# A change to a kernel

A Trainium2 kernel in raw Bass. Each change is traced through the code before it is run; then its result is given, and at the end why.

## The inputs

The reference program's inputs, by name, type and shape:

~~~text
x: float32 [2048, 256]
adj: int32 [2048, 2048]
L0_gnn_x2: float32 [2048, 256]
L0_gnn_v: float32 [2048, 256]
L1_gnn_in_W: float32 [256, 256]
L1_gnn_in_b: float32 [256]
L1_gnn_out_W: float32 [256, 256]
L1_gnn_out_b: float32 [256]
L1_gnn_r_W: float32 [256, 768]
L1_gnn_r_b: float32 [256]
L1_gnn_z_W: float32 [256, 768]
L1_gnn_z_b: float32 [256]
L1_gnn_h_W: float32 [256, 768]
L1_gnn_h_b: float32 [256]
L1_gnn_o1_W: float32 [256, 256]
L1_gnn_o1_b: float32 [256]
L1_gnn_o2_W: float32 [256, 256]
L1_gnn_o2_b: float32 [256]
L2_gnn_W_self: float32 [256, 256]
L2_gnn_b_self: float32 [256]
L2_gnn_W_nb: float32 [256, 256]
L2_gnn_b_nb: float32 [256]
L2_gnn_W_comb: float32 [512, 256]
L2_gnn_b_comb: float32 [256]
L3_gnn_WQ: float32 [256, 256]
L3_gnn_WK: float32 [256, 256]
L3_gnn_WV: float32 [256, 256]
L3_gnn_we: float32 [1, 32]
L3_gnn_be: float32 [1]
~~~

## The kernel

This version passes the check below. Parts that the changes do not touch are left out, as marked.

~~~python
from contextlib import ExitStack
import concourse.bass as bass
from concourse import mybir
ALU = mybir.AluOpType
ACT = mybir.ActivationFunctionType
F32 = mybir.dt.float32
F16 = mybir.dt.float16
BF16 = mybir.dt.bfloat16
I32 = mybir.dt.int32
AX_X = mybir.AxisListType.X
P = 128
N = 2048
D = 256
H = 8
HD = D // H
NT = N // P
DC = D // P
CW = 512
NC = N // CW
STEPS = 5
GATES = 3
EPS = 1e-5
BIG = 2.0 ** 100
STATE_SCALE = 1024.0
def split_halves(nc, eng, hi, lo, src, scale, hi_done):
    nc.vector.tensor_scalar(hi, src, scale, None, ALU.mult).then_inc(hi_done[0], 1)
    hi_done[1] += 1
    eng.wait_ge(hi_done[0], hi_done[1])
    return nc.vector.scalar_tensor_tensor(lo, src, scale, hi, ALU.mult, ALU.subtract)
HG = P // HD
def stack_head(queue, h, stack, hi, lo, order, done):
    fc, r = divmod(h, HG)
    for g, half in enumerate(order):
        queue.dma_start(stack[g * HD:(g + 1) * HD, h, :],
                        (hi, lo)[half][r * HD:(r + 1) * HD, fc, :]).then_inc(done, 16)
    return 16 * len(order)
Q_ORDER = (0, 0, 1, 1)
K_ORDER = (0, 1, 0, 1)
def masked_attention(nc, name, qs, ks, vs, X, adj_in, adj, hard, scale, out_scale, score_bias,
                     hot=None, stacks=(), x_rows=None):
    adj_tiles = adj.rearrange("(t p) n -> t p n", p=P)
    PAIRS = NT // 2
    UNITS = 2 * H
    LAST = PAIRS - 1
    TW = 1024 if hard else 512
    TC = N // TW
    SC = 2
    SW = N // SC
    NB = 4
    CREDIT = 2 * SC * H
    BANKS = [0, 1] if hard else [0, 1, 2, 0, 1, 2, 0, 2]
    EARLY = 2 if hard else 3
    OB = 2 if hard else 1
    low = -2.0 ** 60 if hard else -BIG
    PT = F16 if hard else F32
    with ExitStack() as ctx:
        def sb(n, shape, dt):
            return ctx.enter_context(nc.sbuf_tensor(name + n, shape, dt))
        def sem(n):
            return ctx.enter_context(nc.semaphore(name + n))
        mask = sb("mask", [P, 2, N], F32)
        S = sb("S", [P, NB, N], F32)
        pt_hi = sb("pt_hi", [P, 2, N], F16)
        pt_lo = None if hard else sb("pt_lo", [P, 2, N], F16)
        mn = sb("mn", [P, NB, SC], F32)
        sums = sb("sums", [P, 2, H], F32)
# ... lines 67 to 72 stand in the diff
        ps_O = ctx.enter_context(nc.psum_tensor(name + "psO", [P, OB, H, 2 * HD], F32))
        adj_landed = [sem(f"adj_landed{b}") for b in range(2)]
        adj_used = sem("adj_used")
        scores_ready = sem("scores_ready")
        masked = sem("masked")
# ... lines 78 to 84 stand in the diff
        o_used = sem("o_used")
        ident_ready = sem("ident_ready")
        unbiased = sem("unbiased") if hard else None
        first_mask = sem("first_mask")
        stack_landed = [sem(f"stack_landed{h}") for h in range(1, H)] if stacks else []
        x_landed = sem("x_landed")
        passed_dve = sem("passed_dve")
        passed_pool = sem("passed_pool")
        tail = sem("tail")
        block = ctx.enter_context(nc.Block())
        def spot(i, j):
            return UNITS * i + j, j, j % H, 2 * i + j // H
        def bank(b, c):
# ... lines 98 to 103 stand in the diff
            prologue()
            slot(0, 0)
            slot(0, 1)
            with eng.Fori(0, LAST) as i:
                for j in range(2, UNITS + 2):
                    slot(i, j)
            for j in range(2, UNITS + 2):
                slot(LAST, j)
        def previous(i, j, n):
            return not isinstance(i, int) or 0 <= UNITS * i + j - n < UNITS * PAIRS
        @block.sync
        def _(sp):
            if stacks:
                for h in range(1, H):
                    for stack in stacks:
                        stack_head(sp, h, *stack, stack_landed[h - 1])
            if x_rows is not None:
                for landed in stack_landed:
                    sp.wait_ge(landed, 16 * 4 * len(stacks))
                sp.dma_start(X[:], x_rows).then_inc(x_landed, 16)
            with sp.Fori(1, PAIRS) as i:
                for b in range(2):
                    sp.wait_ge(adj_used, 2 * i + b - 1)
                    sp.dma_start(adj_in[:, b, :],
                                 adj_tiles[bass.ds(2 * i + b, 1)].rearrange("o p n -> (o p) n")
                                 ).then_inc(adj_landed[b], 16)
        @block.gpsimd
        def _(pool):
            pool.memset(ident[:], 0.0).then_inc(ident_ready, 1)
# ... lines 133 to 159 stand in the diff
                u, b, h, q = spot(i, j)
                if stacks and 0 < j < H and chunks[0] == 0 and (not isinstance(i, int) or i == 0):
                    pe.wait_ge(stack_landed[h - 1], 16 * 4 * len(stacks))
                for c in chunks:
                    pe.wait_ge(masked, CREDIT - SC + SC * u + c + 1)
                    for k in range(SW // CW):
                        col = c * SW + k * CW
                        last = nc.tensor.matmul(ps_S[:, c, k * CW:(k + 1) * CW],
                                                qs[:, h, bass.ds(q * P, P)] if not isinstance(q, int)
                                                else qs[:, h, q * P:(q + 1) * P],
                                                ks[:, h, col:col + CW], start=True, stop=True)
                    last.then_inc(scores_ready, 1)
            def flip(i, j, c):
                u, b, h, q = spot(i, j)
# ... lines 174 to 183 stand in the diff
                last.then_inc(transposed, 1)
            def weigh(i, j):
                u, b, h, q = spot(i, j)
                if hard:
# ... lines 188 to 194 stand in the diff
                for t in range(NT):
                    for half in halves:
                        last = nc.tensor.matmul(ps_O[:, (j // H) % OB, h, :], half[:, b % 2, t * P:(t + 1) * P],
                                                vs[:, t, h, :], start=(t == 0 and half is pt_hi),
                                                stop=(t == NT - 1 and half is halves[-1]))
                last.then_inc(pv_done, 1)
            def slot(i, j):
                if valid(i, j):
                    for c in range(EARLY):
                        flip(i, j, c)
                if valid(i, j + 2):
                    scores(i, j + 2, [1])
                if previous(i, j, 1):
                    weigh(i, j - 1)
                if valid(i, j):
                    for c in range(EARLY, TC):
                        flip(i, j, c)
                if valid(i, j + 3):
                    scores(i, j + 3, [0])
            def prologue():
                pe.sem_inc(transposed, NB * TC)
                pe.sem_inc(pv_done, 2)
                pe.wait_ge(ident_ready, 2)
                for j in range(2):
                    scores(0, j, [0, 1])
                scores(0, 2, [0])
            run(pe, prologue, slot)
        @block.scalar
        def _(act):
            def exponent(i, j):
                u, b, h, q = spot(i, j)
                at = b % NB
                act.wait_ge(masked, CREDIT + SC * (u + 1))
                if hard:
                    act.wait_ge(transposed, TC * (u + 1))
                    nc.scalar.activation(hot[:, at, :], S[:, at, :], ACT.Exp, bias=mn[:, at, 1:2],
                                         scale=-1.0).then_inc(probs_ready, 1)
                else:
                    nc.scalar.activation(S[:, at, :], S[:, at, :], ACT.Exp, bias=mn[:, at, 1:2], scale=-1.0,
                                         accum_out=sums[:, (j // H) % 2, h:h + 1]).then_inc(probs_ready, 1)
            def high(i, j, c):
                u, b, h, q = spot(i, j)
                act.wait_ge(transposed, NB * TC + TC * u + c + 1)
                if c == 0:
# ... lines 239 to 244 stand in the diff
                nc.scalar.activation(o_low[:, (j // H) % 2, :, :], ps_O[:, (j // H) % OB, :, HD:2 * HD], ACT.Copy
                                     ).then_inc(olow_ready, 1)
            def slot(i, j):
# ... lines 248 to 253 stand in the diff
                    high(i, j, 0 if hard else TC - 1)
                if previous(i, j, 1) and (j - 1) % H == H - 1:
                    low_out(i, j - 1)
            def prologue():
# ... lines 258 to 263 stand in the diff
        def _(dve):
            def mask_chunk(i, j, c):
                u, b, h, q = spot(i, j)
                if h == 0 and c == 0:
                    dve.wait_ge(adj_used, q + 1)
                if c == 0:
                    if hard:
                        dve.wait_ge(probs_ready, u + 1)
                    else:
                        dve.wait_ge(transposed, TC * (u + 1))
                if c:
                    dve.wait_ge(masked, CREDIT + SC * u + c)
                dve.wait_ge(scores_ready, SC * u + c + 1)
                dve.sem_inc(passed_dve, 1)
                cols = slice(c * SW, (c + 1) * SW)
                nc.vector.tensor_tensor_reduce(S[:, b % NB, cols], ps_S[:, c, :], mask[:, (j // H) % 2, cols], -scale,
                                               mn[:, b % NB, 0:1] if c else -scale * low / 2 if hard else 3.0e38,
                                               ALU.add, ALU.min, accum_out=mn[:, b % NB, c:c + 1]).then_inc(masked, 1)
            def take_half(i, j):
                u, b, h, q = spot(i, j)
                dve.wait_ge(transposed, NB * TC + TC * (u + 1))
                dve.wait_ge(pv_done, u + 1)
                nc.vector.tensor_copy(pt_hi[:, b % 2, TW:2 * TW], ps_T[:, bank(b, 1)[0], :]).then_inc(half_read[1], 1)
            def low_half(i, j, c):
                u, b, h, q = spot(i, j)
                cols = slice(c * TW, (c + 1) * TW)
                dve.wait_ge(hi_ready, TC * u + c + 1)
                nc.vector.tensor_tensor(pt_lo[:, b % 2, cols], ps_T[:, bank(b, c)[0], :], pt_hi[:, b % 2, cols],
                                        ALU.subtract).then_inc(banks_used, 1)
            def add_halves(i, j):
                u, b, h, q = spot(i, j)
                at = (j // H) % 2
                dve.wait_ge(olow_ready, q + 1)
                nc.vector.tensor_tensor(o_sum[:, at], ps_O[:, (j // H) % OB, :, 0:HD], o_low[:, at], ALU.add
                                        ).then_inc(o_used, 1)
                if not hard:
                    nc.vector.reciprocal(rinv[:, at, :], sums[:, at, :]).then_inc(tail, 1)
            def normalise(i, j):
                u, b, h, q = spot(i, j)
                at = (j // H) % 2
                dve.wait_ge(tail, 2 * q + 1)
                dve.wait_ge(o_used, OB + q + 1)
                nc.vector.tensor_tensor(o_sum[:, at], o_sum[:, at],
                                        rinv[:, at, :].rearrange("p (h o) -> p h o", o=1).broadcast_to([P, H, HD]),
                                        ALU.mult).then_inc(tail, 1)
            def add_to_x(i, j):
                u, b, h, q = spot(i, j)
                at = (j // H) % 2
                if hard:
                    dve.wait_ge(o_used, OB + q + 1)
                else:
                    dve.wait_ge(tail, 2 * q + 2)
                if x_rows is not None:
                    dve.wait_ge(x_landed, 16)
                xq = X[:, q, :] if isinstance(q, int) else X[:, bass.ds(q, 1), :].rearrange("p o d -> p (o d)")
                nc.vector.scalar_tensor_tensor(xq, o_sum[:, at].rearrange("p h d -> p (h d)"), out_scale, xq,
                                               ALU.mult, ALU.add)
            def slot(i, j):
                ending = previous(i, j, 2) and (j - 2) % H == H - 1
                if valid(i, j + 2):
                    mask_chunk(i, j + 2, 0)
# ... lines 325 to 331 stand in the diff
                if ending and not hard:
                    normalise(i, j - 2)
                if valid(i, j + 2):
                    mask_chunk(i, j + 2, 1)
                if not hard and valid(i, j):
                    low_half(i, j, 2)
                    low_half(i, j, 3)
                if ending:
                    add_to_x(i, j - 2)
            def prologue():
                dve.sem_inc(masked, CREDIT)
# ... lines 343 to 349 stand in the diff
                    first.then_inc(unbiased, 1)
                    dve.wait_ge(unbiased, 1)
                    first = nc.vector.tensor_scalar(mask[:, 0, :], mask[:, 0, :], score_bias, None, ALU.add)
                first.then_inc(first_mask, 1)
                dve.wait_ge(first_mask, 1)
                for j in range(2):
                    for c in range(SC):
                        mask_chunk(0, j, c)
            run(dve, prologue, slot)
def layer_norm(nc, name, X, ident=None, XT=None, halves=None, saved=None, beside=None, update=None):
    SAVES = 4
    PART = NT // SAVES
    with ExitStack() as ctx:
        def sb(n, shape, dt):
            return ctx.enter_context(nc.sbuf_tensor(name + n, shape, dt))
        def sem(n):
            return ctx.enter_context(nc.semaphore(name + n))
        stats = sb("stats", [P, NT, 6], F32)
        mean_var = sb("mean_var", [P, NT, 2], F32)
        eps = sb("eps", [P, 1], F32)
        std = sb("std", [P, NT], F32)
        rstd = sb("rstd", [P, NT], F32)
        if update is not None:
            jobs, func, bias, YT = update
            ps_y = ctx.enter_context(nc.psum_tensor(name + "ps_y", [P, 4, CW], F32))
            ps_back = ctx.enter_context(nc.psum_tensor(name + "ps_back", [P, 2, 2, D], F32))
            y_made = sem("y_made")
            y_ready = sem("y_ready")
            y_back = sem("y_back")
            x_updated = sem("x_updated")
        stats_done = sem("stats_done")
        moments_done = sem("moments_done")
        std_done = sem("std_done")
        rstd_done = sem("rstd_done")
        eps_done = sem("eps_done")
        normed = sem("normed")
        if XT is not None:
            ps = ctx.enter_context(nc.psum_tensor(name + "ps", [P, 2, CW], F32))
            flipped = sem("flipped")
            read = sem("read")
            hi_done = sem("hi_done")
        if saved is not None:
            written = sem("written")
        block = ctx.enter_context(nc.Block())
        groups = [(fc, c) for c in range(NC) for fc in range(DC)]
        @block.sync
        def _(sp):
            if beside is not None:
                beside.load(sp)
            if saved is not None:
                for k in range(SAVES):
                    tiles = slice(k * PART, (k + 1) * PART)
                    sp.wait_ge(normed, (k + 1) * PART)
                    sp.dma_start(saved[:, tiles, :], X[:, tiles, :]).then_inc(written, 16)
                sp.wait_ge(written, 16 * SAVES)
        @block.tensor
        def _(pe):
            def back(c):
                for n in range(2 * c, 2 * c + 2):
                    pe.wait_ge(y_ready, DC * (c + 1))
                    if n >= 2:
                        pe.wait_ge(x_updated, n - 1)
                    for k in range(2):
                        t = 2 * n + k
                        for fc in range(DC):
                            last = nc.tensor.transpose(ps_back[:, n % 2, k, fc * P:(fc + 1) * P],
                                                       YT[:, fc, t * P:(t + 1) * P], ident[:])
                    last.then_inc(y_back, 1)
            if update is not None:
                for c in range(NC):
                    for oc in range(DC):
                        n = c * DC + oc
                        if n >= 4:
                            pe.wait_ge(y_ready, n - 3)
                        for k, (W, src) in enumerate(jobs):
                            for kc in range(DC):
                                last = nc.tensor.matmul(ps_y[:, n % 4, :], W[:, kc, oc * P:(oc + 1) * P],
                                                        src[:, kc, c * CW:(c + 1) * CW], start=(k == 0 and kc == 0),
                                                        stop=(k == len(jobs) - 1 and kc == DC - 1))
                        last.then_inc(y_made, 1)
                    if c >= 1:
                        back(c - 1)
                back(NC - 1)
            if XT is not None:
                for n, (fc, c) in enumerate(groups):
# ... lines 435 to 437 left out
                    for k in range(CW // P):
                        last = nc.tensor.transpose(ps[:, n % 2, k * P:(k + 1) * P],
                                                   X[:, c * (CW // P) + k, fc * P:(fc + 1) * P], ident[:])
                    last.then_inc(flipped, 1)
# ... lines 442 to 444 left out
        def _(act):
            if update is not None:
                for n in range(NC * DC):
                    c, oc = divmod(n, DC)
# ... lines 449 to 454 left out
            if XT is not None:
                for n, (fc, c) in enumerate(groups):
                    act.wait_ge(flipped, n + 1)
                    nc.scalar.activation(XT[:, fc, c * CW:(c + 1) * CW], ps[:, n % 2, :], ACT.Copy
# ... lines 459 to 462 left out
        def _(dve):
# ... lines 464 to 468 left out
            for n in range(NT // 2):
                pair = slice(2 * n, 2 * n + 2)
                if update is not None:
                    dve.wait_ge(y_back, n + 1)
                    nc.vector.tensor_tensor(X[:, pair, :], ps_back[:, n % 2], X[:, pair, :], ALU.add
# ... lines 474 to 485 left out
            for t in range(NT):
                nc.vector.tensor_scalar(X[:, t, :], X[:, t, :], mean_var[:, t, 0:1], rstd[:, t:t + 1],
                                        ALU.subtract, ALU.mult).then_inc(normed, 1)
            if halves is not None:
                dve.wait_ge(normed, NT)
                nc.vector.tensor_scalar(halves[:, :, 0, :], X[:, :, :], STATE_SCALE, None, ALU.mult
                                        ).then_inc(hi_done, 1)
                dve.wait_ge(hi_done, 1)
                nc.vector.scalar_tensor_tensor(halves[:, :, 1, :], X[:, :, :], STATE_SCALE, halves[:, :, 0, :],
                                               ALU.mult, ALU.subtract)
            if beside is not None:
                beside.degree_parts(dve)
class GatedWeights:
    EACH = GATES * D // 2
    def __init__(self, nc, ctx, ins, G, cparts, gate_bias, sel):
        def sb(n, shape, dt):
            return ctx.enter_context(nc.sbuf_tensor("gw_" + n, shape, dt))
        def sem(n):
            return ctx.enter_context(nc.semaphore("gw_" + n))
        self.nc, self.ins, self.G, self.cparts, self.gate_bias, self.sel = nc, ins, G, cparts, gate_bias, sel
        self.W = [sb("W0", [P, DC, D], F32), sb("W1", [P, DC, D], F32)]
        self.part = sb("part", [P, 2 * DC, GATES, D], F32)
# ... lines 508 to 511 left out
        self.ps = ctx.enter_context(nc.psum_tensor("gw_ps", [P, 2, 2, CW], F32))
        self.psc = ctx.enter_context(nc.psum_tensor("gw_psc", [6, 2, CW], F32))
# ... lines 514 to 520 left out
    def load(self, sp):
# ... lines 522 to 526 left out
        for g, n in enumerate("rzh"):
            w = ins[n + "WT"]
            sp.dma_start(self.part[:, :, g, :], w[0:2 * D, :].rearrange("(c p) f -> p c f", p=P)
# ... lines 530 to 533 left out
    def products(self, pe):
        nc, EACH = self.nc, self.EACH
        pflat = self.part[:].rearrange("p c g f -> p c (g f)")
        pe.wait_ge(self.landed, 16 * self.loads)
        pe.wait_ge(self.chain, 2)
        for half in range(2):
            for s in range(2):
                for kc in range(DC):
                    last = nc.tensor.matmul(self.psc[:, half, 0:EACH], self.bcol[:, s, kc, :],
                                            pflat[:, s * DC + kc, half * EACH:(half + 1) * EACH],
                                            start=(s == 0 and kc == 0), stop=(s == 1 and kc == DC - 1))
        last.then_inc(self.cmade, 1)
        for n in range(2 * DC):
            s, fc = divmod(n, DC)
            if n >= 2:
                pe.wait_ge(self.taken, n - 1)
            for half in range(2):
                for kc in range(DC):
                    last = nc.tensor.matmul(self.ps[:, n % 2, half, 0:EACH], self.W[s][:, kc, fc * P:(fc + 1) * P],
                                            pflat[:, s * DC + kc, half * EACH:(half + 1) * EACH],
                                            start=(kc == 0), stop=(kc == DC - 1))
            last.then_inc(self.made, 1)
    def copies(self, act):
        Gflat = self.G[:].rearrange("p c g f -> p c (g f)")
        for n in range(2 * DC):
            act.wait_ge(self.made, n + 1)
            self.nc.scalar.activation(Gflat[:, n, :].rearrange("p (a e) -> p a e", a=2),
                                      self.ps[:, n % 2, :, 0:self.EACH], ACT.Copy).then_inc(self.taken, 1)
# ... lines 562 to 574 left out
    def degree_parts(self, dve):
# ... lines 576 to 579 left out
        link(nc.vector.tensor_tensor(c_all[:], c_all[:], piece[:, 0, :], ALU.subtract))
        link(nc.vector.tensor_copy(piece[:, 1, :], c_all[:]))
        link(nc.vector.tensor_tensor(piece[:, 2, :], c_all[:], piece[:, 1, :], ALU.subtract))
        link(nc.vector.tensor_scalar(c_all[:], piece[:, 0, :], sel[:, 0:1], None, ALU.mult))
        for k in (1, 2):
            link(nc.vector.scalar_tensor_tensor(c_all[:], piece[:, k, :], sel[:, k:k + 1], c_all[:],
                                                ALU.mult, ALU.add))
        nc.vector.tensor_copy(self.cparts[:], c_all[:])
def soft_inputs(nc, xT, x2T, v, adj, adj_in, ks_stack, qs_stack, vs, in_scale):
    with ExitStack() as ctx:
        def sb(n, shape, dt):
            return ctx.enter_context(nc.sbuf_tensor("si_" + n, shape, dt))
        def sem(n):
            return ctx.enter_context(nc.semaphore("si_" + n))
        raw = [sb(f"raw{n}", [P, DC, N], F32) for n in range(2)]
        raw_v = sb("raw_v", [P, NT * H, HD], F32)
        landed = [[sem(f"landed{n}_{fc}") for fc in range(DC)] for n in range(2)]
        v_landed = sem("v_landed")
        adj_landed = sem("adj_landed")
# ... lines 599 to 604 left out
        def _(sp):
# ... lines 606 to 608 left out
            sp.dma_start(raw_v[:].rearrange("p (t h) d -> p t (h d)", h=H),
# ... lines 610 to 614 left out
            for b in range(2):
                sp.dma_start(adj_in[:, b, :], adj[b * P:(b + 1) * P, :]).then_inc(adj_landed, 16)
            sp.wait_ge(stacked, total)
            sp.wait_ge(adj_landed, 32)
# ... lines 619 to 628 left out
def build_adjacency(nc, adj, stage, A, AT, halves, kept, deg_rows, ident16):
    TPC = CW // P
    GROUP = P // NC
    TBANKS = 3
    with ExitStack() as ctx:
        row_sum = ctx.enter_context(nc.sbuf_tensor("ba_row_sum", [P, NT], F32))
        row_cols = ctx.enter_context(nc.sbuf_tensor("ba_row_cols", [P, NT, P], F16))
        ones_cols = ctx.enter_context(nc.sbuf_tensor("ba_ones_cols", [P, NC, P], F16))
        ps_T = ctx.enter_context(nc.psum_tensor("ba_ps", [P, TBANKS, 8 * P], F16))
        ps_deg = ctx.enter_context(nc.psum_tensor("ba_deg", [P, CW], F32))
# ... lines 639 to 654 left out
        def _(act):
            for t in range(NT):
                act.wait_ge(landed[t % 2], 16 * (t // 2 + 1))
                nc.scalar.activation(A[:, t, :], stage[:, t % 2, :], ACT.Copy, accum_out=row_sum[:, t:t + 1]
                                     ).then_inc(cast, 1)
        @block.tensor
        def _(pe):
            pe.wait_ge(cols_ready, 1)
            for t in range(NT):
                pe.wait_ge(cast, t + 1)
                for g in range(2):
# ... lines 666 to 668 left out
                    for k in range(8):
                        last = nc.tensor.transpose(ps_T[:, n % TBANKS, k * P:(k + 1) * P],
                                                   A[:, t, (8 * g + k) * P:(8 * g + k + 1) * P], ident16[:])
                    last.then_inc(flipped, 1)
# ... lines 673 to 683 left out
                for c in range(NC):
                    last = nc.tensor.matmul(ps_deg[:], ones_cols[:, c, :], A[:, t, c * CW:(c + 1) * CW],
                                            start=(t == 0 and c == 0), stop=(t == NT - 1 and c == NC - 1))
            last.then_inc(summed, 1)
        @block.vector
        def _(dve):
# ... lines 690 to 695 left out
            for t in range(NT):
                at = t // TPC * GROUP
                dve.wait_ge(cast, t + 1)
                nc.vector.tensor_copy(row_cols[:, t, at:at + 3], row_sum[:, t:t + 1].broadcast_to([P, 3])
                                      ).then_inc(cols_ready, 1)
                for g in range(2):
                    n = 2 * t + g
                    dve.wait_ge(flipped, n + 1)
                    nc.vector.tensor_copy(AT[:, 8 * g:8 * g + 8, t * P:(t + 1) * P],
                                          ps_T[:, n % TBANKS, :].rearrange("p (k i) -> p k i", i=P)
# ... lines 706 to 709 left out
def gated_steps(nc, A, AT, ST, halves, G, cparts, deg_rows, gate_bias, ident, work, kept):
    with ExitStack() as ctx:
        def sb(n, shape, dt):
            return ctx.enter_context(nc.sbuf_tensor("gs_" + n, shape, dt))
        def sem(n):
            return ctx.enter_context(nc.semaphore("gs_" + n))
# ... lines 716 to 723 left out
        ps_T = kept[:, DC:2 * DC, :]
# ... lines 725 to 737 left out
        TB = NT // 2
        TC = TB // NC
        LATE = list(range(TB - TC, TB))
        EARLY = list(range(TB - TC))
        READY_TILES = 2 * len(EARLY)
        def steps(eng, chunk):
            for c in range(NC):
                chunk(0, c, c, False, c == NC - 1)
            with eng.Fori(1, STEPS) as s:
                chunk(s, 0, s * NC, True, False)
                with eng.Fori(1, NC - 1) as c:
# ... lines 749 to 752 left out
        def summed_before(s, c, m):
            return kept[:, c * DC + m - DC, :] if isinstance(s, int) and c < 2 and m >= DC else None
        def columns(c):
            return slice(c * CW, (c + 1) * CW) if isinstance(c, int) else bass.ds(c * CW, CW)
        @block.tensor
        def _(pe):
            pe.sem_inc(gate_read, 2)
            pe.sem_inc(gate_ready, 1)
            def flip(s, banks, late):
                for x, b in enumerate(banks):
                    k = turn(s, late, x)
                    pe.wait_ge(lo_done, k + 1)
                    for i in range(2):
                        for fc in range(DC):
                            at, t = (i * DC + fc) * P, 2 * b + i
                            last = nc.tensor.transpose(ps_T[:, b % 2, at:at + P], ST[:, fc, t * P:(t + 1) * P],
                                                       ident[:])
                    last.then_inc(flipped, 1)
            def chunk(s, c, n, first, last_chunk):
# ... lines 772 to 774 left out
                for m in range(MB):
# ... lines 776 to 778 left out
                    for t in range(NT):
# ... lines 780 to 783 left out
                        for half in range(2):
                            last = nc.tensor.matmul(ps_msg[m], halves[:, t, half, fc * P:(fc + 1) * P],
                                                    src[:, t, columns(c)], start=(t == 0 and half == 0),
                                                    stop=(t == NT - 1 and half == 1))
                    last.then_inc(summed, 1)
                for g in range(GATES):
# ... lines 790 to 792 left out
                    for oc in range(DC):
                        k = g * DC + oc
                        pe.wait_ge(gate_read, GB * n + k + 1)
                        pe.sem_inc(passed_pe, 1)
                        out = ps_gate[:, k % 2, :]
                        cols = slice(oc * P, (oc + 1) * P)
                        nc.tensor.matmul(out, cparts[:, g * D + oc * P:g * D + (oc + 1) * P],
                                         deg_rows[:, columns(c)], start=True, stop=False)
                        if g < 2:
                            for kc in range(DC):
                                nc.tensor.matmul(out, G[:, 2 * DC + kc, g, cols], ST[:, kc, columns(c)],
                                                 start=False, stop=False)
                        for m in range(MB):
                            pe.wait_ge(msg_ready, 1 + MB * n + m + 1)
                            last = nc.tensor.matmul(out, G[:, m, g, cols], msg[:, m, :], start=False,
                                                    stop=(g < 2 and m == MB - 1))
                        if g == 2:
                            pe.wait_ge(rs_ready, DC * (n + 1))
                            for kc in range(DC):
                                last = nc.tensor.matmul(out, G[:, 2 * DC + kc, g, cols], r[:, kc, :],
                                                        start=False, stop=(kc == DC - 1))
                        last.then_inc(gate_ready, 1)
            steps(pe, chunk)
        @block.scalar
        def _(act):
            act.sem_inc(msg_ready, 1)
            def high(s, banks, late):
                for x, b in enumerate(banks):
                    act.wait_ge(flipped, turn(s, late, x) + 1)
                    nc.scalar.activation(halves[:, 2 * b:2 * b + 2, 0, :],
                                         ps_T[:, b % 2, :].rearrange("p (k f) -> p k f", k=2), ACT.Copy,
                                         scale=STATE_SCALE).then_inc(hi_done, 1)
            def chunk(s, c, n, first, last_chunk):
                if first:
                    high(s, LATE, True)
                for m in range(MB):
# ... lines 829 to 831 left out
                    else:
                        act.sem_inc(summed, 1)
                    if m == 0:
                        act.wait_ge(gate_ready, 1 + GB * n)
                    nc.scalar.activation(msg[:, m, :], ps_msg[m] if before is None else before, ACT.Copy, scale=1.0 / STATE_SCALE
# ... lines 837 to 848 left out
        def _(dve):
            dve.sem_inc(delta, 1)
            dve.sem_inc(lo_done, 2)
            def low_half(s, banks, late):
                for x, b in enumerate(banks):
                    dve.wait_ge(hi_done, turn(s, late, x) + 1)
                    nc.vector.scalar_tensor_tensor(halves[:, 2 * b:2 * b + 2, 1, :],
                                                   ps_T[:, b % 2, :].rearrange("p (k f) -> p k f", k=2), STATE_SCALE,
                                                   halves[:, 2 * b:2 * b + 2, 0, :], ALU.mult, ALU.subtract
                                                   ).then_inc(lo_done, 1)
            def chunk(s, c, n, first, last_chunk):
                if first:
                    low_half(s, LATE, True)
                st = ST[:, :, columns(c)]
                for oc in range(DC):
                    dve.wait_ge(gate_read, 2 + GB * n + oc + 1)
                    nc.vector.tensor_tensor(r[:, oc, :], r[:, oc, :], ST[:, oc, columns(c)], ALU.mult
                                            ).then_inc(rs_ready, 1)
                if last_chunk:
                    low_half(s, EARLY, False)
                dve.wait_ge(gate_read, 2 + GB * (n + 1))
                nc.vector.tensor_tensor(cand[:], cand[:], st, ALU.subtract).then_inc(delta, 1)
                dve.wait_ge(delta, 1 + 3 * n + 1)
                nc.vector.tensor_tensor(cand[:], cand[:], z, ALU.mult).then_inc(delta, 1)
# ... lines 873 to 875 left out
def feature_matmul(nc, name, YT, jobs, funcs, beside=()):
    func, bias = funcs
    with ExitStack() as ctx:
        ps = ctx.enter_context(nc.psum_tensor(name + "ps", [P, 4, CW], F32))
# ... lines 880 to 892 left out
        def _(pe):
            for n, (c, oc) in enumerate(banks):
                if n >= 4:
                    pe.wait_ge(read, n - 3)
                for k, (W, XT) in enumerate(jobs):
                    for kc in range(DC):
                        last = nc.tensor.matmul(ps[:, n % 4, :], W[:, kc, oc * P:(oc + 1) * P],
                                                XT[:, kc, c * CW:(c + 1) * CW], start=(k == 0 and kc == 0),
                                                stop=(k == len(jobs) - 1 and kc == DC - 1))
                last.then_inc(made, 1)
# ... lines 903 to 908 left out
class MeanWeights:
    def __init__(self, nc, ctx, srcs, Wx, Wa, bias):
        def sb(n, shape, dt):
            return ctx.enter_context(nc.sbuf_tensor("mw_" + n, shape, dt))
# ... lines 913 to 917 left out
        self.ps = ctx.enter_context(nc.psum_tensor("mw_ps", [P, 2, DC, D], F32))
        self.psb = ctx.enter_context(nc.psum_tensor("mw_psb", [P, DC], F32))
# ... lines 920 to 928 left out
    def products(self, pe):
# ... lines 930 to 936 left out
        for oc in range(DC):
            for s in range(2):
                for kc in range(DC):
                    last = nc.tensor.matmul(self.psb[:, oc:oc + 1], C[:, s * DC + kc, oc * P:(oc + 1) * P],
                                            self.b[:, s, kc:kc + 1], start=(s == 0 and kc == 0),
                                            stop=(s == 1 and kc == DC - 1))
        last.then_inc(self.made, 1)
# ... lines 944 to 950 left out
def mean_neighbours(nc, AT, halves, agg, deg_rows, ones16, weights):
    with ExitStack() as ctx:
        rdeg = ctx.enter_context(nc.sbuf_tensor("mn_rdeg", [P, 2, CW], F32))
        top = ctx.enter_context(nc.sbuf_tensor("mn_top", [P, 2, CW], F32))
        ps = ctx.enter_context(nc.psum_tensor("mn_ps", [P, 2, DC, CW], F32))
        ps_deg = ctx.enter_context(nc.psum_tensor("mn_ps_deg", [P, CW], F32))
# ... lines 957 to 966 left out
        def _(pe):
            for c in range(NC):
                cols = slice(c * CW, (c + 1) * CW)
                if c >= 1:
                    pe.wait_ge(chain, 2 * c - 1)
                nc.tensor.matmul(ps_deg[:], ones16[0:1, :], deg_rows[0:1, cols], start=True, stop=True
# ... lines 973 to 975 left out
                for fc in range(DC):
                    for t in range(NT):
                        for half in range(2):
                            last = nc.tensor.matmul(ps[:, c % 2, fc, :], halves[:, t, half, fc * P:(fc + 1) * P],
                                                    AT[:, t, cols], start=(t == 0 and half == 0),
                                                    stop=(t == NT - 1 and half == 1))
                    last.then_inc(made, 1)
# ... lines 983 to 985 left out
        def _(dve):
            for c in range(NC):
                dve.wait_ge(degrees, c + 1)
                nc.vector.tensor_scalar(top[:, c % 2, :], ps_deg[:], 1.0, STATE_SCALE, ALU.max, ALU.mult
# ... lines 990 to 993 left out
                for fc in range(DC):
                    dve.wait_ge(made, DC * c + fc + 1)
                    nc.vector.tensor_tensor(agg[:, fc, c * CW:(c + 1) * CW], ps[:, c % 2, fc, :], rdeg[:, c % 2, :],
                                            ALU.mult).then_inc(read, 1)
                if c == 1:
                    mean_weights.copies(dve)
def hard_inputs(nc, XT, adj, adj_in, WQT, WKT, WVT, we, be, qs, ks, vs, score_bias, q_scale, k_scale, v_scale):
    SCALING = float(HD) ** -0.5
    with ExitStack() as ctx:
        def sb(n, shape, dt):
            return ctx.enter_context(nc.sbuf_tensor("hi_" + n, shape, dt))
        def sem(n):
            return ctx.enter_context(nc.semaphore("hi_" + n))
        W = [sb(f"W{n}", [P, DC, D], F32) for n in range(3)]
        full = [sb(f"full{n}", [P, DC, N], F32) for n in range(2)]
        hi = [sb(f"hi{n}", [P, DC, N], F16) for n in range(2)]
        lo = [sb(f"lo{n}", [P, DC, N], F16) for n in range(2)]
# ... lines 1011 to 1013 left out
        ps = ctx.enter_context(nc.psum_tensor("hi_ps", [P, 4, CW], F32))
        psv = ctx.enter_context(nc.psum_tensor("hi_psv", [P, 2, CW], F32))
# ... lines 1016 to 1027 left out
        EACH = NC * DC
# ... lines 1029 to 1031 left out
        def _(sp):
# ... lines 1033 to 1038 left out
            for b in range(2):
                sp.dma_start(adj_in[:, b, :], adj[b * P:(b + 1) * P, :]).then_inc(stacked, 16)
# ... lines 1041 to 1048 left out
        def _(pe):
            def project(ms):
                for m in ms:
# ... lines 1052 to 1054 left out
                    for kc in range(DC):
                        last = nc.tensor.matmul(ps[:, m % 4, :], W[n][:, kc, oc * P:(oc + 1) * P],
                                                XT[:, kc, c * CW:(c + 1) * CW], start=(kc == 0),
                                                stop=(kc == DC - 1))
                    last.then_inc(made, 1)
            def values(ts):
                for t in ts:
                    if t >= 2:
                        pe.wait_ge(vread, t - 1)
                    for kc in range(DC):
                        last = nc.tensor.matmul(psv[:, t % 2, 0:D], XT[:, kc, t * P:(t + 1) * P], W[2][:, kc, :],
                                                start=(kc == 0), stop=(kc == DC - 1))
                    last.then_inc(vmade, 1)
# ... lines 1068 to 1073 left out
        def _(act):
            act.wait_ge(consts, 1)
            for m, (n, oc, c) in enumerate(banks):
                act.wait_ge(made, m + 1)
                cols = slice(c * CW, (c + 1) * CW)
                nc.scalar.activation(full[n][:, oc, cols], ps[:, m % 4, :], ACT.Identity,
# ... lines 1080 to 1082 left out
                nc.scalar.activation(hi[n][:, oc, cols], full[n][:, oc, cols], ACT.Copy).then_inc(high_done, 1)
        @block.vector
        def _(dve):
            def low(ms):
                for m in ms:
                    n, oc, c = banks[m]
                    cols = slice(c * CW, (c + 1) * CW)
                    dve.wait_ge(high_done, m + 1)
                    nc.vector.tensor_tensor(lo[n][:, oc, cols], full[n][:, oc, cols], hi[n][:, oc, cols],
                                            ALU.subtract).then_inc(halves_done, 1)
            def values(ts):
                for t in ts:
                    dve.wait_ge(vmade, t + 1)
                    pv = psv[:, t % 2, 0:D].rearrange("p (h d) -> p h d", h=H)
# ... lines 1097 to 1100 left out
            nc.vector.tensor_scalar(score_bias[:], be_raw[:], q_scale * k_scale, None, ALU.mult)
            nc.vector.tensor_scalar(we_col[:, 1:2], we_col[:, 0:1], k_scale, None, ALU.mult).then_inc(consts, 1)
            low(range(EACH))
            values(range(V_FIRST))
            low(range(EACH, 2 * EACH))
# ... lines 1106 to 1115 left out
def resnorm_kernel(nc, ins, out, spill):
    rows = "(t p) d -> p t d"
    ctx = ExitStack()
    with ctx:
        def sb(scope, name, shape, dt):
            return scope.enter_context(nc.sbuf_tensor(name, shape, dt))
# ... lines 1122 to 1130 left out
        G = sb(ctx, "G", [P, 3 * DC, GATES, D], F32)
        side = G[:].rearrange("p c g f -> p (c g f)")[:, 0:DC * N]
# ... lines 1133 to 1138 left out
        with ExitStack() as att:
            qs = sb(att, "qs0", [P, H, N], F16)
            ks = sb(att, "ks0", [P, H, N], F16)
            vs = sb(att, "vs0", [P, NT, H, 2 * HD], F16)
            adj_in = sb(att, "adj_in0", [P, 2, N], I32)
# ... lines 1144 to 1146 left out
            soft_inputs(nc, ins["xT"], ins["x2T"], ins["L0_gnn_v"], ins["adj"], adj_in, *stacks, vs, IN_SCALE)
            masked_attention(nc, "a0_", qs, ks, vs, X, adj_in, ins["adj"], False,
                             float(HD) ** -0.5 / IN_SCALE ** 2, 1.0 / IN_SCALE, None, stacks=stacks,
                             x_rows=ins["x"].rearrange(rows, p=P))
        with ExitStack() as graph:
            AT = sb(graph, "AT", [P, NT, N], F16)
            halves = sb(graph, "halves", [P, NT, 2, D], F16)
            ST = sb(graph, "ST", [P, DC, N], F32)
            deg_rows = sb(graph, "deg_rows", [6, N], F16)
# ... lines 1156 to 1158 left out
            with ExitStack() as propagation:
                A = sb(propagation, "A", [P, NT, N], F16)
                kept = propagation.enter_context(nc.psum_tensor("kept", [P, 2 * DC, CW], F32))
# ... lines 1162 to 1164 left out
            with ExitStack() as read_out:
# ... lines 1166 to 1168 left out
                HT = sb(read_out, "HT", [P, DC, N], F32)
# ... lines 1170 to 1175 left out
            with ExitStack() as mean:
                agg = sb(mean, "agg", [P, DC, N], F32)
                YT = sb(mean, "YT", [P, DC, N], F32)
# ... lines 1179 to 1184 left out
                XT = side.rearrange("p (c n) -> p c n", c=DC)
                layer_norm(nc, "n2_", X, ident, XT, update=([(Wx, ST), (Wa, agg)], ACT.Relu, mb, YT))
        Q_SCALE, K_SCALE, V_SCALE = 64.0, 256.0, 64.0
        with ExitStack() as att:
            qs = sb(att, "qs3", [P, H, N], F16)
            ks = sb(att, "ks3", [P, H, N], F16)
            vs = sb(att, "vs3", [P, NT, H, 2 * HD], F16)
            score_bias = sb(att, "score_bias", [P, 1], F32)
            adj_in = sb(att, "adj_in3", [P, 2, N], I32)
            hard_inputs(nc, XT, ins["adj"], adj_in, ins["WQT"], ins["WKT"], ins["WVT"], ins["L3_gnn_we"],
                        ins["L3_gnn_be"], qs, ks, vs, score_bias, Q_SCALE, K_SCALE, V_SCALE)
            masked_attention(nc, "a3_", qs, ks, vs, X, adj_in, ins["adj"], True, 2.0 ** 66, 1.0 / (V_SCALE * H),
# ... lines 1197 to 1229 left out
~~~

## The check

Each version is built for the chip and then run in the instruction-level simulator with its race detector on. The run must end, and the outputs must be finite and agree with the reference within bounds. A version can fail by a data race, a semaphore race, a deadlock, NaN or inf, wrong values, a read of memory that it has not written, or a refusal by the build. The simulator fills memory that was never written with NaN and refuses most reads of bytes that still belong to an earlier tile.

## Change 1, to the kernel above

~~~diff
--- before.py
+++ after.py
@@ -67,6 +67,7 @@
         rinv = sb("rinv", [P, 2, H], F32)
         o_low = sb("o_low", [P, 2, H, HD], F32)
         o_sum = sb("o_sum", [P, 2, H, HD], F32)
+        pt_full = None if hard else sb("pt_full", [P, 2, TW], F32)
         ident = sb("ident", [P, P], PT)
         ps_S = ctx.enter_context(nc.psum_tensor(name + "psS", [P, SC, SW], F32))
         ps_T = ctx.enter_context(nc.psum_tensor(name + "psT", [P, max(BANKS) + 1, TW], PT))
@@ -78,7 +79,9 @@
         probs_ready = sem("probs_ready")
         transposed = sem("transposed")
         hi_ready = sem("hi_ready")
+        first_used = sem("first_used")
         banks_used = sem("banks_used")
+        pool_low = sem("pool_low")
         half_read = [sem(f"half_read{c}") for c in range(2)]
         pv_done = sem("pv_done")
         olow_ready = sem("olow_ready")
@@ -98,6 +101,17 @@
             n = (TC * b + c) % len(BANKS)
             back = next(d for d in range(1, len(BANKS) + 1) if BANKS[(n - d) % len(BANKS)] == BANKS[n])
             return BANKS[n], back
+        def bank_free(pe, i, j, c):
+            u, b = spot(i, j)[:2]
+            back = bank(b, c)[1]
+            if hard:
+                pe.wait_ge(half_read[c], u + 1)
+                return
+            units, user = divmod(c - back, TC)
+            if user == 0:
+                pe.wait_ge(first_used, 2 + u + units + 1)
+            else:
+                pe.wait_ge(banks_used, (TC - 1) * (2 + u + units) + user)
         def valid(i, j):
             return not isinstance(i, int) or UNITS * i + j < UNITS * PAIRS
         def run(eng, prologue, slot):
@@ -133,27 +147,59 @@
             pool.wait_ge(ident_ready, 1)
             pool.affine_select(out=ident[:], in_=ident[:], compare_op=ALU.not_equal, fill=1.0, base=0,
                                pattern=[[-1, P]], channel_multiplier=1).then_inc(ident_ready, 1)
-            def make_mask(i, b):
-                if not isinstance(i, int):
-                    pool.wait_ge(adj_landed[b], 16 * i)
-                pool.wait_ge(masked, CREDIT + SC * H * (2 * i + b - 1))
-                pool.sem_inc(passed_pool, 1)
-                if hard:
+            if hard:
+                def make_mask(i, b):
+                    if not isinstance(i, int):
+                        pool.wait_ge(adj_landed[b], 16 * i)
+                    pool.wait_ge(masked, CREDIT + SC * H * (2 * i + b - 1))
+                    pool.sem_inc(passed_pool, 1)
                     nc.gpsimd.tensor_scalar(mask[:, b, :], adj_in[:, b, :], 0.0, low, ALU.is_le, ALU.mult
                                             ).then_inc(unbiased, 1)
                     pool.wait_ge(unbiased, 2 * i + b + 1)
                     pool.sem_inc(passed_pool, 1)
                     nc.gpsimd.tensor_scalar(mask[:, b, :], mask[:, b, :], score_bias, None, ALU.add
                                             ).then_inc(adj_used, 1)
-                else:
-                    nc.gpsimd.tensor_scalar(mask[:, b, :], adj_in[:, b, :], 0.0, low, ALU.is_le, ALU.mult
-                                            ).then_inc(adj_used, 1)
-            pool.wait_ge(first_mask, 1)
-            pool.sem_inc(adj_used, 1)
-            make_mask(0, 1)
-            with pool.Fori(1, PAIRS) as i:
-                for b in range(2):
-                    make_mask(i, b)
+                pool.wait_ge(first_mask, 1)
+                pool.sem_inc(adj_used, 1)
+                make_mask(0, 1)
+                with pool.Fori(1, PAIRS) as i:
+                    for b in range(2):
+                        make_mask(i, b)
+            else:
+                PARTS = 4
+                MW = N // PARTS
+                def low_first(i, j):
+                    u, b, h, q = spot(i, j)
+                    pool.wait_ge(first_used, 2 + u + 1)
+                    nc.gpsimd.tensor_tensor(pt_lo[:, b % 2, 0:TW], pt_full[:, b % 2, :], pt_hi[:, b % 2, 0:TW],
+                                            ALU.subtract).then_inc(pool_low, 1)
+                def mask_part(i, j):
+                    u, b, h, q = spot(i, j)
+                    at = (j // H + 1) % 2
+                    cols = slice(h * MW, (h + 1) * MW)
+                    if h == 0:
+                        if at == 0:
+                            pool.wait_ge(adj_landed[0], 16 * (i + 1))
+                        elif not isinstance(i, int) or i > 0:
+                            pool.wait_ge(adj_landed[1], 16 * i)
+                        pool.wait_ge(masked, CREDIT + SC * H * q)
+                        pool.sem_inc(passed_pool, 1)
+                    part = nc.gpsimd.tensor_scalar(mask[:, at, cols], adj_in[:, at, cols], 0.0, low, ALU.is_le,
+                                                   ALU.mult)
+                    if h == PARTS - 1:
+                        part.then_inc(adj_used, 1)
+                def pair(i, last):
+                    for j in range(UNITS):
+                        low_first(i, j)
+                        if j % H < PARTS and not (last and j >= H):
+                            mask_part(i, j)
+                pool.sem_inc(pool_low, 2)
+                pool.wait_ge(first_mask, 1)
+                pool.sem_inc(adj_used, 1)
+                pair(0, False)
+                with pool.Fori(1, LAST) as i:
+                    pair(i, False)
+                pair(LAST, True)
         @block.tensor
         def _(pe):
             def scores(i, j, chunks):
@@ -174,10 +220,7 @@
                 src = hot[:, b % NB, :] if hard else S[:, b % NB, :]
                 at, back = bank(b, c)
                 pe.wait_ge(probs_ready, (NB if hard else 0) + u + 1)
-                if hard:
-                    pe.wait_ge(half_read[c], u + 1)
-                else:
-                    pe.wait_ge(banks_used, len(BANKS) + TC * u + c + 1 - back)
+                bank_free(pe, i, j, c)
                 for k in range(TW // P):
                     last = nc.tensor.transpose(ps_T[:, at, k * P:(k + 1) * P],
                                                src[:, c * TW + k * P:c * TW + (k + 1) * P], ident[:])
@@ -188,7 +231,8 @@
                     for c in range(TC):
                         pe.wait_ge(half_read[c], u + 2)
                 else:
-                    pe.wait_ge(banks_used, len(BANKS) + TC * (u + 1))
+                    pe.wait_ge(banks_used, (TC - 1) * (2 + u + 1))
+                    pe.wait_ge(pool_low, 2 + u + 1)
                 if h == 0:
                     pe.wait_ge(o_used, q + 1)
                 halves = [pt_hi] if hard else [pt_hi, pt_lo]
@@ -239,6 +283,10 @@
                     act.wait_ge(pv_done, u + 1)
                 nc.scalar.activation(pt_hi[:, b % 2, c * TW:(c + 1) * TW], ps_T[:, bank(b, c)[0], :], ACT.Copy
                                      ).then_inc(half_read[c] if hard else hi_ready, 1)
+            def copy_first(i, j):
+                u, b, h, q = spot(i, j)
+                act.wait_ge(pool_low, u + 1)
+                nc.scalar.activation(pt_full[:, b % 2, :], ps_T[:, bank(b, 0)[0], :], ACT.Copy).then_inc(first_used, 1)
             def low_out(i, j):
                 u, b, h, q = spot(i, j)
                 act.wait_ge(pv_done, 2 + u + 1)
@@ -248,6 +296,8 @@
                 if not hard and valid(i, j):
                     for c in range(TC - 1):
                         high(i, j, c)
+                        if c == 0:
+                            copy_first(i, j)
                 if valid(i, j + 1):
                     exponent(i, j + 1)
                 if valid(i, j):
@@ -258,6 +308,8 @@
                 if hard:
                     act.sem_inc(half_read[0], 1)
                     act.sem_inc(probs_ready, NB)
+                else:
+                    act.sem_inc(first_used, 2)
                 exponent(0, 0)
             run(act, prologue, slot)
         @block.vector
@@ -325,7 +377,6 @@
                 if ending:
                     add_halves(i, j - 2)
                 if not hard and valid(i, j):
-                    low_half(i, j, 0)
                     low_half(i, j, 1)
                 if hard and valid(i, j):
                     take_half(i, j)
@@ -343,7 +394,7 @@
                 if hard:
                     dve.sem_inc(half_read[1], 1)
                 else:
-                    dve.sem_inc(banks_used, len(BANKS))
+                    dve.sem_inc(banks_used, 2 * (TC - 1))
                 dve.sem_inc(o_used, OB)
                 first = nc.vector.tensor_scalar(mask[:, 0, :], adj_in[:, 0, :], 0.0, low, ALU.is_le, ALU.mult)
                 if hard:
~~~

### Trace

**1. Diff, hunk by hunk.**
- `pt_full`: new SBUF buffer [P, 2, 512] F32, soft mode only.
- `first_used`, `pool_low`: new semaphores.
- `bank_free`: new helper that picks the wait guarding a `ps_T` bank.
- Pool: the hard mask loop is kept but nested. The soft branch gains `low_first` (`pt_lo` columns 0:512) and `mask_part` (quarters of 512 columns).
- `flip`: calls `bank_free`.
- `weigh`: new `banks_used` threshold, plus a `pool_low` wait.
- ACT: `copy_first`, called after `high(i, j, 0)`, with 2 initial credits on `first_used`.
- DVE: `low_half(i, j, 0)` removed, and the credit becomes `2 * (TC - 1)` = 6.

**2. Bank map.** Soft mode has TW=512 and TC=4. For even b, chunks 0..3 use banks 0,1,2,0 with back 2,5,3,3. For odd b they use banks 1,2,0,2 with back 3,3,3,2. Since 4·16 is a multiple of 8, j in place of u keeps the same phase.

**3. Does each `bank_free` threshold name the previous user?** `banks_used` is 6+3u before unit u's lows, and `first_used` is 2+u before unit u's copy.
- Even c0: -2 gives (-1, 2), threshold 3(u+1)+2, so chunk 2 of u-1 has been read.
- Even c1: -4 gives (-1, 0), `first_used` ≥ u+2, so the copy of u-1 is done.
- Even c2: -1 gives (-1, 3), so chunk 3 of u-1.
- Even c3: 0 gives (0, 0), `first_used` ≥ u+3, so this unit's copy.
- Odd c0: (-1, 1). Odd c1: (-1, 2). Odd c2: (-1, 3). Odd c3: (0, 1), threshold 3(u+2)+1, so this unit's chunk 1.

At u=0 the waits are banks_used 5, first_used 2, banks_used 6 and first_used 3. The first three are met by credits, the last by a real copy. A middle unit, u=17 (odd), waits 55, 56, 57, 58. After unit 16 the count is 6+51=57, and low 1 of unit 17 makes 58. At u=127 c0 waits 385, and 6+3·127=387 covers u-1 fully. All match.

**4. Is `high(u,0)`'s read of the bank covered when PE waits only `first_used`?** ACT issues `high(0)` then `copy_first`. The Trainium skill's PSUM page calls the ScalarE queue strict FIFO and says engine-attached updates fire on completion. For an even unit's c3, `flip` overwrites bank 0 after the copy has completed, and `high(0)` sits in front of it. The cover rests on this FIFO, since PE need not have seen `hi_ready` yet.

**5. Does Pool read finished `pt_hi` bytes?** `low_first` waits `first_used` ≥ u+3 and reads `pt_hi[:, b % 2, 0:TW]`, written by `high(u,0)`. No `hi_ready` wait stands there. The order is again `high(0)` before `copy_first` on one FIFO engine, then the copy's completion. Both are activations on one FIFO engine, so there is no reason for the second to finish first. This is the thinnest link, if the detector wanted a semaphore for each write. The printed `score_bias` write without an increment, followed by `we_col ... .then_inc(consts, 1)`, shows the style but does not prove this case. It stays as residual risk.

**6. `pt_full` reuse.** `copy_first(u)` waits `pool_low` ≥ u+1. With 2 credits, that means Pool finished units 0..u-2, and u-2 is the last reader of this parity. u=0 and u=1 pass on credits; u=2 needs 3, which is unit 0 finished. Every element of the slot is written before Pool reads it.

**7. `pt_lo` and `pt_hi` reuse.** `high(u,0)` has `pv_done` ≥ u+1 before it. With PE's 2 credits, weigh(u-2) is over. That wait precedes `copy_first`, so `first_used` carries it to Pool before Pool overwrites `pt_lo`. Conversely, high(u+2,0) overwrites `pt_hi` only after weigh(u), which itself waited `pool_low` ≥ u+3, so Pool's read is over.

**8. `weigh` inputs.** It needs `banks_used` ≥ 3(u+3) = 6+3(u+1), lows 1..3 of u, and `pool_low` ≥ u+3, low 0 of u. `pt_hi` chunks 0..3 arrive through DVE's `hi_ready` ≥ 4u+4. Three waits may precede the first matmul. The hard branch already has two `half_read` waits plus `o_used`.

**9. Masks.** For j<8, `at`=1 and the tile is 2i+1. For j≥8, `at`=0 and the tile is 2i+2.
- Pair 0, j=0: no landing wait, `masked` ≥ 32. `soft_inputs` loaded both adj tiles.
- Pair 0, j=8: `adj_landed[0]` ≥ 16, which SP's iteration i=1 gives for tile 2. `masked` ≥ 32+16, so tile 0's units are finished and `mask[0]` is free.
- Pair 3, j=0: `adj_landed[1]` ≥ 48, tile 7. `masked` ≥ 32+96, so tiles 0..5 are finished.
- Pair 7: j<4 makes tile 15 and j≥8 is skipped. SP's b=0 load at i=7 gave tile 14, used in pair 6.

Four parts of 512 cover 2048 columns. `adj_used` ends at 1+15=16, and tile 15 needs 16.

**10. Do parts 0..2, without increments, reach DVE safely?** Only part 3 increments. The GPSIMD page warns that consecutive Pool instructions are not a barrier between cores. Here each core keeps its own 16 partitions in order, and part 3 completes only when all eight cores have finished. No Pool instruction reads another core's output. SP's overwrite of `adj_in` is guarded by the same increment.

**11. Cycle search.** Tile q+1's mask is asked for by DVE in slot 8q+6. Pool makes its last part after low_first(8q+3), which needs flip(8q+3, 0) and two ACT operations, none of which needs mask q+1. mask_part(8q) waits for masks of units below 8q, the last issued in DVE slot 8q-3. copy_first(u) waits for Pool at u-2, which has at most mask_part(u-3) before it. PE's even c3 wait needs ACT's `high(0)` and copy, which of this unit's chunks need only c0. The odd c3 wait needs DVE low 1 after `mask_chunk(u+2,0)`, whose scores came in PE slot u-1. `mask_chunk(u+2,1)` follows low 1. weigh(u-1) needs Pool unit u-1, available before slot u ends. SP needs `adj_used` of tiles two back. No cycle appears.

**12. Semaphore ownership.** `first_used` is raised by ACT only, `pool_low` and `adj_used` by Pool only, `banks_used` by DVE only. Thresholds name ordered counts. `hi_ready` still gets four increments a unit, so `TC * u + c + 1` holds for c=1..3.

**13. Operands and collisions.** Pool touches `pt_full`, `pt_hi` and `pt_lo`, all SBUF. ACT may read PSUM, and F32 to F32 Copy is exact, so `pt_lo` chunk 0 has the same value as before. Chunk 0's bank has only ACT readers now, so no ACT/DVE overlap arises in it. Shapes are all [128, 512].

**14. Space.** Soft attention: 16384+32768+8192+8192+32+64+64+2048+2048+512+4096 = 74400 B. qs, ks, vs and adj_in: 98304 B. X and G: 34816 B. The sum is 207520 B against about 212,800 B, leaving about 5,300 B. The outer tensors in the omitted lines take some of this. Those with visible use are small (an F32 identity is 512 B, `cparts` as BF16 1536 B), so a fit is likely but not fully closed. The stack sources are not printed; `X` is loaded only after the stacks land, which fits their lying in X and `side`. PSUM is unchanged at 16 KiB.

**15. Hard mode.** `bank_free` waits `half_read[c]` ≥ u+1 as before, and `make_mask` keeps its lines. `pt_full` is None and untouched.

**16. Weighing.** No fault was found. The riskiest new access is Pool's read of `pt_hi[:, b % 2, 0:TW]`, closed by `pool.wait_ge(first_used, 2 + u + 1)` together with ACT's FIFO order. Smaller doubts are a detector that rejects that implied order, and the SBUF margin. The forecast is a pass.

Verdict before the run: it passes the check (chance of passing: 83 in 100).

### Result

The version passed the check.

## Why change 1 passed

A near version failed with a data race:

~~~text
RaceCondition: Single-core race (core 0)
READ(adj_in0) without proper synchronization with prior op WRITE(adj_in0) that updates a0_adj_landed1 to 112, but this READ only waited on a0_adj_landed1 >= 96. The prior op is SDMA packets on HWDGE queue of SP (qSPDynamicHW) engines 0,1,2,3,4,5,6,7,8,9,10,11,12,13,14,15 (#89 on engine 0).
[cut]
~~~

From that version to this one:

~~~diff
--- before.py
+++ after.py
@@ -181,5 +181,5 @@
                         if at == 0:
                             pool.wait_ge(adj_landed[0], 16 * (i + 1))
-                        elif not isinstance(i, int):
+                        elif not isinstance(i, int) or i > 0:
                             pool.wait_ge(adj_landed[1], 16 * i)
                         pool.wait_ge(masked, CREDIT + SC * H * q)
~~~

The easiest place to break is the last pair, which is unrolled in Python. `pool.Fori(1, LAST)` covers i = 1 to 6 with a loop variable, and `pair(LAST, True)` then calls `mask_part` with the plain int 7. Its j = 0 part reads `adj_in[:, 1, ...]` for tile 15, which SP's seventh b = 1 load brings in and which raises `adj_landed[1]` to 16·7 = 112.

The line `elif not isinstance(i, int) or i > 0:` keeps the wait for that int and exempts only pair 0, whose tile 1 was landed by `soft_inputs`. The near version had `elif not isinstance(i, int):`. It skipped the wait for i = 7, so the last one made was 16·6 = 96. The message says exactly this: the write "updates a0_adj_landed1 to 112", the read "only waited on a0_adj_landed1 >= 96".

The `masked` wait does not help, since it orders nothing after that load. The buffer 0 branch waits without any int test and needs 112 in pair 6, its last use.

The deciding rule comes from the code and the message. The Trainium skill's DMA page agrees: only the full completion increment shows that data has landed. The simulator pass proves nothing about a chip.

The trace in hindsight. The forecast was right. Step 9 came closest: it checked pairs 0 and 3 and the tile numbers of pair 7, but never set down the pair 7 wait, 16·7 = 112, nor tested the `isinstance` condition on the int 7. That left the riskiest line unclosed, and step 16 named the `pt_hi` read instead.

Step 13 is false in "Chunk 0's bank has only ACT readers now": for even b chunk 3 also uses bank 0, and `low_half(i, j, 3)` reads it on DVE; only chunk 0's own data is read by ACT alone.

The result settles, for this checker, step 5's doubt about the order implied by ACT's queue and step 14's doubt about space. Step 14 guessed at omitted tensors.

To carry over. When a loop is split into an unrolled first trip, a `Fori` and an unrolled last trip, evaluate each wait guarded by `isinstance(i, int)` for the last trip's int as well, and compare its threshold with the DMA that fills the buffer for that trip.
